# A change to a kernel

A Trainium2 kernel in Tile for eight cores. Each change is traced through the code before it is run; then its result is given, and at the end why.

## The reference

~~~python
import numpy as np
import jax
import jax.numpy as jnp
def _softmax(x, axis=-1):
    return jax.nn.softmax(x, axis=axis)
def _gelu(x):
    return jax.nn.gelu(x, approximate=True)
def _silu(x):
    return jax.nn.silu(x)
def _sigmoid(x):
    return jax.nn.sigmoid(x)
def _layernorm(x, axis=-1, eps=1e-05):
    m = jnp.mean(x, axis=axis, keepdims=True)
    v = jnp.var(x, axis=axis, keepdims=True)
    return (x - m) / jnp.sqrt(v + eps)
def _scatter_add(tgt, idx, src, axis=0):
    return tgt.at[idx].add(src)
def _segment_sum(src, seg, n):
    return jax.ops.segment_sum(src, seg, n)
kernel_name = 'mk_rec_standalone_d1_rec_r8_120f6f'
def setup_float32(seed: int=0):
    np.random.seed(seed)
    _w = jnp.asarray
    def _rec_inputs():
        import jax
        import jax.numpy as jnp
        _rk = jax.random.key(0)
        r_x = -0.000611745 + 1.00059 * jax.random.normal(jax.random.fold_in(_rk, 1), (2048, 39, 16), jnp.float32)
        return r_x
    r_x = _rec_inputs()
    def _L0_rec_setup():
        import jax, jax.numpy as jnp
        import numpy as np
        key = jax.random.key(0)
        k1, k2, k3 = jax.random.split(key, 3)
        B, M, D = (512, 39, 16)
        H = [128, 128]
        x = jax.random.normal(k1, (B, M, D), dtype=jnp.float32)
        W0 = jax.random.normal(k2, (1, M * M, H[0]), dtype=jnp.float32) * 0.05
        W1 = jax.random.normal(k3, (1, M * H[0], H[1]), dtype=jnp.float32) * 0.05
        return {'x': x, 'W0': W0, 'W1': W1}
    _L0_rec_all = _L0_rec_setup()
    _L0_rec_in = {k: v for k, v in _L0_rec_all.items() if k in ('W0', 'W1')}
    del _L0_rec_all
    return {'r_x': r_x, 'L0_rec_W0': _L0_rec_in['W0'], 'L0_rec_W1': _L0_rec_in['W1']}
def reference_float32(r_x, L0_rec_W0, L0_rec_W1):
    import jax
    import jax.numpy as jnp
    def _L0_rec_ref(x, W0, W1):
        import jax, jax.numpy as jnp
        import numpy as np
        m = x.shape[1]
        x0 = x
        xk = x
        outs = []
        for W in (W0, W1):
            Hk = xk.shape[1]
            Hn = W.shape[-1]
            Wr = W.reshape(m, Hk, Hn)
            xk = jnp.einsum('bid,bjd,ijh->bhd', x0, xk, Wr)
            outs.append(xk)
        result = jnp.concatenate(outs, axis=1)
        return jnp.sum(result, axis=-1)
    y = _L0_rec_ref(r_x, L0_rec_W0, L0_rec_W1)
    return y
_drawn_inputs = setup_float32
def setup_float32(seed=0):
    import zlib
    import numpy as np
    out = dict(_drawn_inputs(seed))
    spreads = {}
    factors = {}
    for name, (base, spread) in spreads.items():
        noise = np.random.default_rng([zlib.crc32(name.encode()), seed]).standard_normal(out[name].shape)
        drawn = base * np.exp(spread * noise) if base else spread * noise
        out[name] = jnp.asarray(drawn.astype(out[name].dtype))
    for name, factor in factors.items():
        out[name] = (out[name] * factor).astype(out[name].dtype)
    return out
def setup_inputs():
    return {k: jnp.asarray(v).astype(jnp.bfloat16) for k, v in setup_float32(0).items()}
def reference(**inputs):
    out = reference_float32(**{k: v.astype(jnp.float32) for k, v in inputs.items()})
    return jax.tree.map(lambda v: v.astype(jnp.bfloat16), out)
~~~

## The kernel

This version passes the check below.

~~~python
import numpy as np
import ml_dtypes
import concourse.bass as bass
from concourse import mybir
from concourse.replica_groups import get_cc_xor_peer_info
M = 39
SH = [(0, 0, 0), (1, 10, 19), (3, 18, 33), (16, 22, 28), (0, 7, None)]
PAIRS = [(0, 1), (0, 2), (1, 2), (0, 3), (1, 3), (2, 3), (0, 4)]
def input_shard_spec():
    return {"r_x": (("core_a", "core_b", "hbm"), None, None)}
def _consts():
    sel = np.zeros((128, 5, 128), np.float32)
    for v in range(5):
        for k in range(3):
            if SH[v][k] is None:
                continue
            for i in range(M):
                src = (i + SH[v][k]) % M
                sel[src, v, k * M + i] = 1
                sel[64 + src, v, k * M + i] = 1
    e39 = np.zeros((128, M), np.float32)
    for i in range(M):
        e39[i, i] = 1
    ident = np.eye(128, dtype=np.float32)
    mask = np.zeros((128, 2), np.float32)
    for p in range(128):
        mask[p, (p // 16) % 2] = 1
    blob = np.concatenate([sel.reshape(128, 640), e39, ident, np.zeros((128, 1), np.float32)], axis=1)
    idx = np.zeros((117, 14), np.uint32)
    for t, (u, v) in enumerate(PAIRS):
        for k in range(3):
            for i in range(M):
                if SH[v][k] is None or SH[u][k] is None:
                    continue
                p = (i + SH[u][k]) % M
                q = (i + SH[v][k]) % M
                idx[k * M + i, 2 * t] = p * M + q
                idx[k * M + i, 2 * t + 1] = q * M + p
    return blob.astype(ml_dtypes.bfloat16), idx, mask
def kernel(tc, ins, outs):
    nc = tc.nc
    with tc.manual_schedule():
        _body(tc, nc, ins, outs)
def _body(tc, nc, ins, outs):
    bf = mybir.dt.bfloat16
    f32 = mybir.dt.float32
    x, W0, W1, out = ins["r_x"], ins["L0_rec_W0"], ins["L0_rec_W1"], outs[0]
    blob, idxn, maskn = _consts()
    NB = blob.shape[1]
    cb = nc.inline_tensor(blob, name="cblob")
    ci = nc.inline_tensor(idxn, name="cidx")
    cm = nc.inline_tensor(maskn, name="cmask")
    KR = [117, 117, 117, 117, 117, 117, 78]
    TA = [0, 1, 2, 3, 4, 6, 5]
    TB = [1, 2, 3, 0, 4, 6, 5]
    POOLB = [0, 5]
    HWT = [1, 3, 6]
    A = nc.scalar.copy
    V = nc.vector.tensor_copy
    TT = ("T0", "T1", "T2", "T3")
    LL = ("L0", "L1", "L2", "L3")
    GI = ((0, 14), (14, 27), (27, 40))
    with tc.sbuf_pool(name="sb", bufs=1) as sb, tc.psum_pool(name="ps", bufs=1) as pp, \
            tc.tile_pool(name="dr", bufs=1, space=bass.MemoryType.DRAM) as dr:
        xsA = [sb.tile([128, 64, 16], bf, name=f"xsA{g}") for g in range(2)]
        xsB = sb.tile([M, 128, 16], bf, name="xsB")
        xd = dr.tile([2 * M, 2048], bf, name="xd")
        cb0 = sb.tile([128, 256], bf, name="cb0")
        cb1 = sb.tile([128, NB - 256], bf, name="cb1")
        cit = sb.tile([128, 14], mybir.dt.uint32, name="cit")
        cmt = sb.tile([128, 2], f32, name="cmt")
        w0g = [sb.tile([128, 2, 128], bf, name=f"w0g{t}") for t in range(7)]
        w0s = [sb.tile([128, 128], bf, name=f"w0s{t}") for t in range(7)]
        w1 = [sb.tile([128, 13, 128], bf, name=f"w1_{p}") for p in range(3)]
        recv = [sb.tile([128, 8, 256], bf, name=f"recv{h}") for h in range(2)]
        ot = [sb.tile([128, 256], bf, name=f"ot{h}") for h in range(2)]
        warm = sb.tile([128, 512], bf, name="warm")
        XR = [117, 117, 117, 117, 78]
        XA = [[sb.tile([128, 1024], bf, name=f"xA{v}g{g}") for g in range(2)] for v in range(5)]
        XB = [sb.tile([128, 2048], bf, name=f"xB{v}") for v in range(5)]
        Z = [[sb.tile([128, 2048], bf, name=f"z{t}h{h}") for t in range(7)] for h in range(2)]
        x1 = [[sb.tile([128, 4, 128], bf, name=f"x1h{h}k{k}") for k in range(4)] for h in range(2)]
        xb = [sb.tile([128, 16, 2, 40], bf, name=f"xb{h}") for h in range(2)]
        gs = [[sb.tile([128, b - a, 128], bf, name=f"gs{h}_{a}") for a, b in GI] for h in range(2)]
        def xtile(h, v, m):
            if h == 0:
                return XA[v][m // 8][:, (m % 8) * 128:(m % 8 + 1) * 128]
            return XB[v][:, m * 128:(m + 1) * 128]
        def load_xA(g):
            nc.sync.dma_start(out=xsA[g][64 * g:64 * g + M], in_=x[64 * g:64 * g + 64, :, :].rearrange("b i d -> i b d"))
        W0v = W0[0]
        def segs(t):
            for k, s in enumerate(SH[PAIRS[t][1]]):
                if s is None:
                    continue
                n = M - s
                nc.sync.dma_start(out=w0g[t][k * M:k * M + n], in_=bass.AP(W0v.tensor, W0v.offset + s * 128, [[40 * 128, n], [38 * s * 128, 2], [1, 128]]))
                if s:
                    nc.sync.dma_start(out=w0g[t][k * M + n:(k + 1) * M], in_=bass.AP(W0v.tensor, W0v.offset + n * 128, [[40 * 128, s], [38 * n * 128, 2], [1, 128]]))
        def xbload(v):
            nk = 3 if v < 4 else 2
            s0 = SH[v][0]
            st = SH[v][1] - SH[v][0]
            a = xd[:]
            nc.sync.dma_start(out=XB[v][0:nk * M], in_=bass.AP(a.tensor, a.offset + s0 * 2048, [[st * 2048, nk], [2048, M], [1, 2048]]))
        load_xA(0)
        nc.scalar.dma_start(out=cit[0:117], in_=ci[:, :])
        nc.scalar.dma_start(out=cb0[:], in_=cb[:, 0:256])
        load_xA(1)
        nc.sync.dma_start(out=cb1[:], in_=cb[:, 256:NB])
        nc.sync.dma_start(out=xsB[:], in_=x[128:256, :, :].rearrange("b i d -> i b d"))
        nc.sync.dma_start(out=cmt[:], in_=cm[:, :])
        segs(1)
        for k in range(2):
            nc.sync.dma_start(out=xd[k * M:(k + 1) * M], in_=xsB.rearrange("p b d -> p (b d)"))
        segs(3)
        xbload(2)
        xbload(3)
        segs(6)
        xbload(4)
        for p in range(3):
            nc.sync.dma_start(out=w1[p][:], in_=W1[0, 13 * 128 * p:13 * 128 * (p + 1)].rearrange("(i j) h -> j i h", j=128))
        nc.vector.memset(warm[:], 0.0)
        for t in range(7):
            if t in HWT:
                continue
            for o in range(2):
                nc.gpsimd.indirect_dma_start(
                    out=w0g[t][0:117, o, :], out_offset=None, in_=W0[0],
                    in_offset=bass.IndirectOffsetOnAxis(ap=cit[0:117, 2 * t + o:2 * t + o + 1], axis=0))
        for h in range(2):
            for s in range(2):
                nc.gpsimd.tensor_copy(xb[h][:, :, s, 39:40], cmt[:, s:s + 1].unsqueeze(1).to_broadcast([128, 16, 1]))
        e39 = cb1[:, 384:423]
        ident = cb1[:, 423:551]
        def selw(v):
            return cb0[:, v * 128:(v + 1) * 128] if v < 2 else cb1[:, (v - 2) * 128:(v - 1) * 128]
        def bank(tag, nm):
            return pp.tile([128, 512], f32, name=nm, tag=tag)
        ring = [0]
        def selA(v, c):
            g, n = c // 2, c % 2
            pt = bank(TT[ring[0] % 4], f"psA{v}{c}")
            ring[0] += 1
            nc.tensor.matmul(pt[:], lhsT=selw(v)[64 * g:64 * g + M], rhs=xsA[g][64 * g:64 * g + M, 32 * n:32 * n + 32, :].rearrange("p b d -> p (b d)"), start=True, stop=True)
            return XA[v][g][0:XR[v], n * 512:(n + 1) * 512], pt[0:XR[v]]
        def selB(v, c):
            pt = bank(TT[ring[0] % 4], f"psB{v}{c}")
            ring[0] += 1
            nc.tensor.matmul(pt[:], lhsT=selw(v)[0:M], rhs=xsB[:, 32 * c:32 * c + 32, :].rearrange("p b d -> p (b d)"), start=True, stop=True)
            return XB[v][0:XR[v], c * 512:(c + 1) * 512], pt[0:XR[v]]
        def zmul(h, t, eng):
            u, v = PAIRS[t]
            r = KR[t]
            if h == 0:
                for g in range(2):
                    eng.tensor_mul(Z[h][t][0:r, g * 1024:(g + 1) * 1024], XA[u][g][0:r], XA[v][g][0:r])
            else:
                eng.tensor_mul(Z[h][t][0:r], XB[u][0:r], XB[v][0:r])
        def w0add(t):
            r = KR[t]
            nc.vector.tensor_add(w0s[t][0:r], w0g[t][0:r, 0], w0g[t][0:r, 1])
            if t == 6:
                nc.vector.tensor_scalar_mul(w0s[6][0:M], w0s[6][0:M], 0.5)
        def l1(h, pl, t):
            r = KR[t]
            T = (TA, TB)[h]
            for m in range(16):
                nc.tensor.matmul(pl[m // 4][:, (m % 4) * 128:(m % 4 + 1) * 128], lhsT=Z[h][t][0:r, m * 128:(m + 1) * 128], rhs=w0s[t][0:r],
                                 start=(t == T[0] and m % 4 == 0), stop=(t == T[-1]), skip_group_check=True)
        def x1ev(h, pl):
            for k in range(4):
                (A if k % 2 == 0 else V)(x1[h][k].rearrange("p a b -> p (a b)"), pl[k][:])
        def xt(h, tags):
            px = [bank(tags[k], f"px{h}{k}") for k in range(2)]
            for m in range(16):
                nc.tensor.matmul(px[m // 8][:, (m % 8) * M:(m % 8 + 1) * M], lhsT=xtile(h, 0, m)[0:117], rhs=e39[0:117], start=True, stop=True)
            for k in range(2):
                for s in range(2):
                    nc.scalar.mul(xb[h][:, 8 * k:8 * k + 8, s, 0:M], px[k][:, 0:312].rearrange("p (m i) -> p m i", i=M), cmt[:, s:s + 1])
        def gpass(h, k, tags, engs):
            i0, i1 = GI[k]
            ni = i1 - i0
            w = 2 * ni
            pg = [bank(tags[q], f"pg{h}{k}{q}") for q in range(4)]
            for m in range(16):
                for q in range(4):
                    nc.tensor.matmul(pg[q][:, m * w:(m + 1) * w], lhsT=x1[h][m // 4][32 * q:32 * q + 32, m % 4],
                                     rhs=xb[h][32 * q:32 * q + 32, m, :, i0:i1], start=True, stop=True)
            gv = gs[h][k].rearrange("p i (m q s) -> p q m s i", q=4, s=2)
            for q in range(4):
                engs[q](gv[:, q], pg[q][:, 0:32 * ni].rearrange("p (m s i) -> p m s i", s=2, i=ni))
        def w1mm(h, po, i0, i1):
            for i in range(i0, i1):
                k = [k for k in range(3) if GI[k][0] <= i < GI[k][1]][0]
                lhs = gs[h][k][:, i - GI[k][0]]
                if i < M:
                    nc.tensor.matmul(po[:, 128:256], lhsT=lhs, rhs=w1[i // 13][:, i % 13], start=(i == 0), stop=(i == M - 1), skip_group_check=True)
                else:
                    nc.tensor.matmul(po[:, 0:128], lhsT=lhs, rhs=ident, start=False, stop=True, skip_group_check=True)
        pw = bank("L0", "pw")
        def dummy(n):
            for _ in range(n):
                nc.tensor.matmul(pw[:], lhsT=warm[:, 0:128], rhs=warm[:], start=True, stop=True)
        dummy(6)
        for g in range(2):
            evs = [(selA(0, 2 * g), selA(1, 2 * g)), (selA(0, 2 * g + 1), selA(1, 2 * g + 1))]
            for e0, e1 in evs:
                A(*e0)
                V(*e1)
        for c in range(4):
            A(*selA(2, c))
            dummy(1)
        zmul(0, 0, nc.vector)
        w0add(0)
        plA = [bank(t, f"plA{t}") for t in LL]
        l1(0, plA, 0)
        zmul(0, 1, nc.vector)
        w0add(1)
        for c in range(4):
            A(*selA(3, c))
        l1(0, plA, 1)
        zmul(0, 2, nc.vector)
        w0add(2)
        for c in range(4):
            A(*selA(4, c))
        l1(0, plA, 2)
        for c in range(4):
            A(*selB(0, c))
        zmul(0, 3, nc.vector)
        w0add(3)
        l1(0, plA, 3)
        for c in range(4):
            A(*selB(1, c))
        zmul(0, 5, nc.gpsimd)
        zmul(0, 4, nc.vector)
        w0add(4)
        l1(0, plA, 4)
        xt(0, TT[0:2])
        zmul(0, 6, nc.vector)
        w0add(6)
        w0add(5)
        l1(0, plA, 6)
        l1(0, plA, 5)
        xt(1, TT[2:4])
        for t in POOLB:
            zmul(1, t, nc.gpsimd)
        zmul(1, TB[0], nc.vector)
        x1ev(0, plA)
        plB = [bank(t, f"plB{t}") for t in TT]
        for k, t in enumerate(TB):
            if k and t not in POOLB:
                zmul(1, t, nc.vector)
            l1(1, plB, t)
            if 1 <= k <= 3:
                gpass(0, k - 1, LL, (A, A, A, A))
        x1ev(1, plB)
        poA = bank("L0", "poA")
        w1mm(0, poA, 0, 20)
        gpass(1, 0, TT, (A, V, A, V))
        w1mm(0, poA, 20, 40)
        V(ot[0][:], poA[:, 0:256])
        gpass(1, 1, LL, (A, V, A, V))
        gpass(1, 2, TT, (A, V, A, V))
        poB = bank("L0", "poB")
        w1mm(1, poB, 0, 40)
        V(ot[1][:], poB[:, 0:256])
        ov = out[:, :].rearrange("(r h p) f -> h p r f", r=8, h=2)
        with tc.collective(replica_groups=[list(range(8))], shared_outs=[recv[0][:], recv[1][:]], sems=2) as cc:
            for arm in tc.SwitchCoreId([mybir.EngineType.Pool, mybir.EngineType.SP], n=128):
                r = arm.logical % 8
                if r == 0:
                    cc.wait_entry_barrier(synchronizes=[recv[0][:], recv[1][:]])
                    for h in range(2):
                        nc.sync.dma_start(out=ov[h, :, 0], in_=ot[h][:])
                        cc.wait_inc(cc.sems[h], 7 * 8, acquire=[recv[h][:]])
                        nc.sync.dma_start(out=ov[h, :, 1:8], in_=recv[h][:, 1:8])
                else:
                    pi = get_cc_xor_peer_info(arm.logical, r, node_id_4=arm.node_id_4)
                    mask, n = 0, 0
                    for bit in range(16):
                        if (pi.peer_dma_mask >> bit) & 1 and n < 8:
                            mask |= 1 << bit
                            n += 1
                    for h in range(2):
                        cc.remote_dma(recv[h][:, r], ot[h][:], remote_sem=cc.sems[h], pid=pi.peer_pid, routing_id=pi.peer_routing_id, dma_engine_mask=mask)
~~~

## The check

Each version is built for the chip and then run in the instruction-level simulator with its race detector on. The run must end, and the outputs must be finite and agree with the reference within bounds. A version can fail by a data race, a semaphore race, a deadlock, NaN or inf, wrong values, a read of memory that it has not written, or a refusal by the build. The simulator fills memory that was never written with NaN and refuses most reads of bytes that still belong to an earlier tile. Tile gives a tile its slot at its first write; tiles of one tag take their slots in the order in which the code first writes them, while other ready work may be reordered; a deadlock over slots is found when the kernel is built.

## Change 1, to the kernel above

~~~diff
--- before.py
+++ after.py
@@ -51,15 +51,15 @@
     ci = nc.inline_tensor(idxn, name="cidx")
     cm = nc.inline_tensor(maskn, name="cmask")
     KR = [117, 117, 117, 117, 117, 117, 78]
-    TA = [0, 1, 2, 3, 4, 6, 5]
-    TB = [1, 2, 3, 0, 4, 6, 5]
-    POOLB = [0, 5]
+    TA = [0, 1, 2, 3, 4, 5, 6]
+    TB = [1, 2, 5, 3, 4, 6, 0]
+    POOLB = [5, 0]
     HWT = [1, 3, 6]
     A = nc.scalar.copy
     V = nc.vector.tensor_copy
     TT = ("T0", "T1", "T2", "T3")
     LL = ("L0", "L1", "L2", "L3")
-    GI = ((0, 14), (14, 27), (27, 40))
+    GI = ((0, 16), (16, 30), (30, 40))
     with tc.sbuf_pool(name="sb", bufs=1) as sb, tc.psum_pool(name="ps", bufs=1) as pp, \
             tc.tile_pool(name="dr", bufs=1, space=bass.MemoryType.DRAM) as dr:
         xsA = [sb.tile([128, 64, 16], bf, name=f"xsA{g}") for g in range(2)]
@@ -103,9 +103,9 @@
             st = SH[v][1] - SH[v][0]
             a = xd[:]
             nc.sync.dma_start(out=XB[v][0:nk * M], in_=bass.AP(a.tensor, a.offset + s0 * 2048, [[st * 2048, nk], [2048, M], [1, 2048]]))
+        nc.sync.dma_start(out=cb0[:], in_=cb[:, 0:256])
         load_xA(0)
-        nc.scalar.dma_start(out=cit[0:117], in_=ci[:, :])
-        nc.scalar.dma_start(out=cb0[:], in_=cb[:, 0:256])
+        nc.sync.dma_start(out=cit[0:117], in_=ci[:, :])
         load_xA(1)
         nc.sync.dma_start(out=cb1[:], in_=cb[:, 256:NB])
         nc.sync.dma_start(out=xsB[:], in_=x[128:256, :, :].rearrange("b i d -> i b d"))
@@ -121,6 +121,7 @@
         for p in range(3):
             nc.sync.dma_start(out=w1[p][:], in_=W1[0, 13 * 128 * p:13 * 128 * (p + 1)].rearrange("(i j) h -> j i h", j=128))
         nc.vector.memset(warm[:], 0.0)
+        nc.scalar.copy(w1[0][:, 0, 0:8], warm[:, 0:8])
         for t in range(7):
             if t in HWT:
                 continue
@@ -137,16 +138,13 @@
             return cb0[:, v * 128:(v + 1) * 128] if v < 2 else cb1[:, (v - 2) * 128:(v - 1) * 128]
         def bank(tag, nm):
             return pp.tile([128, 512], f32, name=nm, tag=tag)
-        ring = [0]
-        def selA(v, c):
+        def selA(v, c, tag):
             g, n = c // 2, c % 2
-            pt = bank(TT[ring[0] % 4], f"psA{v}{c}")
-            ring[0] += 1
+            pt = bank(tag, f"psA{v}{c}")
             nc.tensor.matmul(pt[:], lhsT=selw(v)[64 * g:64 * g + M], rhs=xsA[g][64 * g:64 * g + M, 32 * n:32 * n + 32, :].rearrange("p b d -> p (b d)"), start=True, stop=True)
             return XA[v][g][0:XR[v], n * 512:(n + 1) * 512], pt[0:XR[v]]
-        def selB(v, c):
-            pt = bank(TT[ring[0] % 4], f"psB{v}{c}")
-            ring[0] += 1
+        def selB(v, c, tag):
+            pt = bank(tag, f"psB{v}{c}")
             nc.tensor.matmul(pt[:], lhsT=selw(v)[0:M], rhs=xsB[:, 32 * c:32 * c + 32, :].rearrange("p b d -> p (b d)"), start=True, stop=True)
             return XB[v][0:XR[v], c * 512:(c + 1) * 512], pt[0:XR[v]]
         def zmul(h, t, eng):
@@ -198,73 +196,76 @@
                     nc.tensor.matmul(po[:, 128:256], lhsT=lhs, rhs=w1[i // 13][:, i % 13], start=(i == 0), stop=(i == M - 1), skip_group_check=True)
                 else:
                     nc.tensor.matmul(po[:, 0:128], lhsT=lhs, rhs=ident, start=False, stop=True, skip_group_check=True)
-        pw = bank("L0", "pw")
-        def dummy(n):
-            for _ in range(n):
-                nc.tensor.matmul(pw[:], lhsT=warm[:, 0:128], rhs=warm[:], start=True, stop=True)
-        dummy(6)
-        for g in range(2):
-            evs = [(selA(0, 2 * g), selA(1, 2 * g)), (selA(0, 2 * g + 1), selA(1, 2 * g + 1))]
-            for e0, e1 in evs:
-                A(*e0)
-                V(*e1)
+        pw = bank("L3", "pw")
+        for _ in range(7):
+            nc.tensor.matmul(pw[:], lhsT=warm[:, 0:128], rhs=warm[:], start=True, stop=True)
+        ev = {}
+        for (v, c, tag) in ((0, 0, "T0"), (1, 0, "T1"), (0, 1, "T2"), (0, 2, "L0"), (1, 1, "T3"), (1, 2, "L1"), (0, 3, "L2"), (1, 3, "L3")):
+            ev[v, c] = selA(v, c, tag)
         for c in range(4):
-            A(*selA(2, c))
-            dummy(1)
+            A(*ev[0, c])
+            V(*ev[1, c])
+        CO = (0, 2, 1, 3)
+        def selsA(v, tags):
+            es = [selA(v, CO[k], tags[k]) for k in range(4)]
+            for e in es:
+                A(*e)
+        def selsB(v, tags):
+            es = [selB(v, k, tags[k]) for k in range(4)]
+            for e in es:
+                A(*e)
+        selsA(2, TT)
+        selsA(3, LL)
         zmul(0, 0, nc.vector)
         w0add(0)
-        plA = [bank(t, f"plA{t}") for t in LL]
+        plA = [bank(t, f"plA{t}") for t in TT]
         l1(0, plA, 0)
         zmul(0, 1, nc.vector)
         w0add(1)
-        for c in range(4):
-            A(*selA(3, c))
+        selsA(4, LL)
         l1(0, plA, 1)
         zmul(0, 2, nc.vector)
         w0add(2)
-        for c in range(4):
-            A(*selA(4, c))
+        selsB(0, LL)
         l1(0, plA, 2)
-        for c in range(4):
-            A(*selB(0, c))
         zmul(0, 3, nc.vector)
         w0add(3)
+        zmul(0, 5, nc.gpsimd)
         l1(0, plA, 3)
-        for c in range(4):
-            A(*selB(1, c))
-        zmul(0, 5, nc.gpsimd)
+        selsB(1, LL)
         zmul(0, 4, nc.vector)
         w0add(4)
+        xt(0, LL[0:2])
         l1(0, plA, 4)
-        xt(0, TT[0:2])
         zmul(0, 6, nc.vector)
         w0add(6)
         w0add(5)
+        xt(1, LL[2:4])
+        l1(0, plA, 5)
         l1(0, plA, 6)
-        l1(0, plA, 5)
-        xt(1, TT[2:4])
         for t in POOLB:
             zmul(1, t, nc.gpsimd)
         zmul(1, TB[0], nc.vector)
         x1ev(0, plA)
-        plB = [bank(t, f"plB{t}") for t in TT]
+        plB = [bank(t, f"plB{t}") for t in LL]
         for k, t in enumerate(TB):
             if k and t not in POOLB:
                 zmul(1, t, nc.vector)
             l1(1, plB, t)
             if 1 <= k <= 3:
-                gpass(0, k - 1, LL, (A, A, A, A))
+                gpass(0, k - 1, TT, (A, A, A, A))
         x1ev(1, plB)
-        poA = bank("L0", "poA")
-        w1mm(0, poA, 0, 20)
-        gpass(1, 0, TT, (A, V, A, V))
-        w1mm(0, poA, 20, 40)
+        poA = bank("T0", "poA")
+        w1mm(0, poA, 0, 30)
+        gpass(1, 0, LL, (A, V, A, V))
+        w1mm(0, poA, 30, 40)
         V(ot[0][:], poA[:, 0:256])
-        gpass(1, 1, LL, (A, V, A, V))
-        gpass(1, 2, TT, (A, V, A, V))
+        gpass(1, 1, TT, (A, V, A, V))
         poB = bank("L0", "poB")
-        w1mm(1, poB, 0, 40)
-        V(ot[1][:], poB[:, 0:256])
+        w1mm(1, poB, 0, 16)
+        gpass(1, 2, ("T0", "L1", "L2", "L3"), (A, V, A, V))
+        w1mm(1, poB, 16, 40)
+        A(ot[1][:], poB[:, 0:256])
         ov = out[:, :].rearrange("(r h p) f -> h p r f", r=8, h=2)
         with tc.collective(replica_groups=[list(range(8))], shared_outs=[recv[0][:], recv[1][:]], sems=2) as cc:
             for arm in tc.SwitchCoreId([mybir.EngineType.Pool, mybir.EngineType.SP], n=128):
~~~

### Trace

1. Hunks in order.
 - Constants: `TA`, `TB` and `POOLB` are permuted. `GI` becomes 16/14/10, touching the gs tiles, the pg widths and the slicing in `w1mm`.
 - Loads: cb0 moves first on the sync queue, and cit moves from scalar to sync.
 - After the memset of `warm`, a new `nc.scalar.copy(w1[0][:, 0, 0:8], warm[:, 0:8])` touches w1[0].
 - `selA` and `selB` take explicit tags.
 - Main body: pw moves to L3; eight sel tiles are opened before any eviction; plA moves to TT and plB to LL; px moves to LL; gpass(0) moves to TT; poA moves to T0; `w1mm` for h=1 is split around `gpass(1, 2, ("T0", "L1", "L2", "L3"), ...)`; ot[1] is evicted by ScalarE.

2. `GI`: does each pg fit one bank? For k=0, ni=16 and w=32, so m=15 writes columns 480..511 and the bank holds exactly 512. For k=1, w=28 and the last column is 447. For k=2, w=20 and the last is 319. The evictions read `0:32*ni`, which is 512, 448 and 320. The rhs slice `i0:i1` ends at 40, the width of xb. The gs tiles total 40*128 elements as before. Each pg is read only where it was written.

3. `TA` and `TB`: is each group opened once and closed last? For h=0, l1 is called with t=0,1,2,3,4,5,6, so start falls at t=0 and stop at t=6. For h=1 the loop runs over TB itself: start at t=1, stop at t=0. With m%4==0 starting each bank, the four matmuls m=0..3 clear the bank's bits once and then overwrite disjoint columns, as the Trainium skill's PSUM page describes for a zero region. Every t from 0 to 6 appears once in both lists.

4. Is every Z written before it is read? For h=0, Z5 = XA2*XA3 is emitted on gpsimd after `selsA(2, TT)` and `selsA(3, LL)`. Z6 needs XA4, emitted well before it. For h=1, t=5 and t=0 are in `POOLB` and emitted before the loop, t=1 is emitted as `TB[0]`, and 2, 3, 4, 6 come inside the loop before their l1. XB0 and XB1 come from selsB; XB2, XB3 and XB4 from xbload. w0s 0..6 are all added before the matching l1 for h=0 and are reused for h=1. No operand lacks an earlier writer.

5. The moved loads: cit is written by sync before the gpsimd indirect DMAs read `cit[0:117, ...]`. cb0 is written before `selw(0)`. The names and ranges match, and a wait on the DMA orders each read.

6. The new copy: what does it leave in w1[0]? Code order is:
 - `nc.sync.dma_start(out=w1[p][:], in_=W1[0, 13*128*p:...])` for p=0,1,2,
 - `nc.vector.memset(warm[:], 0.0)`,
 - `nc.scalar.copy(w1[0][:, 0, 0:8], warm[:, 0:8])`.

 The DMA covers all of w1[0], including `[:, 0, 0:8]`. The copy is a later write to overlapping bytes, so the tracked write-after-write dependency makes ScalarE wait for that DMA's completion. The final contents of `w1[0][:, 0, 0:8]` are therefore zero. Does any later load restore them? Between this line and the `w1mm` reads, nothing printed writes w1. No race arises, because the two writes are ordered; the order is the harmful one.

7. Who reads those bytes? `w1mm` at i=0 uses `rhs=w1[i // 13][:, i % 13]`, that is `w1[0][:, 0]`, all 128 columns, with start=True into `po[:, 128:256]`. Columns 128..135 then start from zero instead of the i=0 product. Matmuls i=1..38 add normally. Output features 128..135 of every batch row, in both halves and on all eight cores, lose one of their 39 i-terms.

8. How large is the loss? The i-terms are alike in variance, so the missing one is about sqrt(1/39) = 0.16 of such an output's spread. W1 has spread 0.05 and x1 about 2 per element. With 39*128 terms per output and 16 values of d summed, the outputs are near 28 in spread, so the error is about 4.5 on eight columns. Over all outputs this is about 4 percent in relative norm. Bf16 rounding of one output is below one percent. The bounds of the check are not printed.

9. Does the copy's wait also close a cycle? ScalarE stands at that copy until w1[0] is loaded. The sync queue before it holds cb0, cit, cb1, cmt, xsA, xsB, xd, the segs and xbload 2, 3, 4. The xd writes need xsB and the xbloads need xd. None of them needs a ScalarE result: ScalarE writes XB0 and XB1, not XB2 to XB4. The copy delays ScalarE but does not block it for ever.

10. Slots, first trips: pw holds L3 for seven matmuls and no later access, so (1,3) takes L3 after them. The eight tiles sit in T0 to T3 and L0 to L3 and are all evicted by `A(*ev[0, c])` and `V(*ev[1, c])` before selsA(2) reuses TT and selsA(3) reuses LL. `CO` order 0,2,1,3 alternates row halves g=0 and g=1, but consecutive matmuls lie in different banks, and a bank takes its next matmul only after the earlier sel tile in it is evicted, so the row-tile hazard of the PSUM page is not met.

11. Slots, middle and last: plA takes TT after the sel2 evictions; selsA(4), selsB(0), selsB(1) and then px use LL, each evicted in code before the next. plB takes LL after the px reads, and gpass(0) takes TT after x1ev(0). poA takes T0 after gpass(0,2); gpass(1,0) takes LL after x1ev(1); gpass(1,1) takes T0 after `V(ot[0][:], poA[:, 0:256])`. poB takes L0 after gpass(1,0). The last gpass avoids L0 and uses T0, L1, L2 and L3, so poB stays open undisturbed. No cycle appears.

12. The split `w1mm`: calls 0..16 need only gs k=0, and 16..40 need k=1 and k=2, written by gpass(1,1) and gpass(1,2) beforehand. For h=0, 0..30 covers k=0 and k=1. The identity matmul at i=39 writes `po[:, 0:128]` with start=False, where i=0's start cleared the bits, so it overwrites. ScalarE reading fp32 PSUM into bf16 SBUF for ot[1] is legal.

13. Weighing: the schedule, slots and shapes hold. Step 6 is certain on every schedule that keeps the tracked dependency: finite, wrong numbers in features 128..135. The remaining doubt is how loose the bounds are. The forecast is wrong values at the final comparison.

Verdict before the run: it gives wrong values (chance of passing: 8 in 100).

### Result

The version gave wrong values.

~~~text
AssertionError: relative error 3.904761e-02 > 2e-2
assert 0.03904761442731928 < 0.02
~~~

## Trying a fix

Steps 6 to 8 found it: relative error 0.03904761 against 0.02 matches step 8's 4 percent, from the `nc.scalar.copy` zeroing `w1[0][:, 0, 0:8]` after its load. A repair must let the load write last; moving memset and copy above the `w1` loop keeps both.

~~~diff
--- before.py
+++ after.py
@@ -119,8 +119,8 @@
         segs(6)
         xbload(4)
+        nc.vector.memset(warm[:], 0.0)
+        nc.scalar.copy(w1[0][:, 0, 0:8], warm[:, 0:8])
         for p in range(3):
             nc.sync.dma_start(out=w1[p][:], in_=W1[0, 13 * 128 * p:13 * 128 * (p + 1)].rearrange("(i j) h -> j i h", j=128))
-        nc.vector.memset(warm[:], 0.0)
-        nc.scalar.copy(w1[0][:, 0, 0:8], warm[:, 0:8])
         for t in range(7):
             if t in HWT:
~~~

The load of `w1[0]` now follows the copy and overwrites all its bytes, so `w1mm` at i=0 reads true weights. The load gains a wait on ScalarE, whose copy waits only for the memset of `warm`, so no cycle forms. No space is added. The predicted loss of eight columns accounts for nearly the whole measured 0.039, which leaves little room for a hidden second numeric fault; a race masked by ScalarE's former wait for the load of `w1[0]` is the remaining risk. Chance of passing: 94 in 100.

The patched version passed the check.

The run confirms that with the `w1` loads after the copy the outputs meet the bounds; the patched version was not run on a chip. The patch cures the fault and keeps the copy. It adds an order that the weights do not need: the load of `w1[0]` waits for the memset and the copy. A destination that nothing reads would avoid that. No other printed line needs mending.

## Why change 1 failed

The deciding rule comes from the code: a reader gets the last write before it in program order, and tracked ordering enforces that order, not the one intended. Before the change, the loads were the only printed writes to `w1`, so nothing could come after them.

A chip would be harmed too: the overwrite is in the program itself and in order, so the same weights are lost (not run).

The trace in hindsight. Steps 6 and 7 decided it, and both hold. Step 8's estimate of about 4 percent recounts to about 0.038 when the first-layer outputs, of root mean square about 9 against 28, are included; bf16 rounding and the particular weights drawn can account for the small rest.

Step 6 rests on the builder tracking the overlapping writes; finite wrong values of the predicted size fit that, and so does the pass once the two writes are swapped. The doubt left in steps 8 and 13 over the bounds is settled by the printed limit. The patched version keeps the new tags, slots, `GI`, orders and load moves and passes, which agrees with steps 2 to 5 and 10 to 12 in the simulator. The wait of ScalarE that step 9 weighs is gone from it, so that run does not test step 9; the failing run does, since it reached the comparison of values and so met no deadlock. The pass does not settle whether the new schedule is right on a chip.

To carry over. When a change adds an early dummy or warm-up instruction, check that its destination is not a buffer already loaded and still to be read: tracked ordering makes such an overwrite deterministic instead of preventing it.
